# A change to a kernel

A Trainium2 kernel in raw Bass. Each change is traced through the code before it is run; then its result is given, and at the end why.

## The inputs

From the reference program:

~~~python
kernel_name = 'mk_conv_seq_d1_conv_nhwc256_r2_4ada1e'
~~~

The reference program's inputs, by name, type and shape:

~~~text
x: float32 [16, 32, 32, 128]
L0_conv_ln_gamma: float32 [128]
L0_conv_ln_beta: float32 [128]
L0_conv_mlp_w1: float32 [32, 4]
L0_conv_mlp_b1: float32 [32]
L0_conv_mlp_w2: float32 [4, 32]
L0_conv_mlp_b2: float32 [4]
L0_conv_in_w: float32 [256, 128]
L0_conv_in_b: float32 [256]
L0_conv_gru_wih_f: float32 [384, 256]
L0_conv_gru_whh_f: float32 [384, 128]
L0_conv_gru_bih_f: float32 [384]
L0_conv_gru_bhh_f: float32 [384]
L0_conv_gru_wih_b: float32 [384, 256]
L0_conv_gru_whh_b: float32 [384, 128]
L0_conv_gru_bih_b: float32 [384]
L0_conv_gru_bhh_b: float32 [384]
L0_conv_out_w: float32 [128, 256]
L0_conv_out_b: float32 [128]
~~~

## The kernel

This version passes the check below. Parts that the changes do not touch are left out, as marked.

~~~python
from contextlib import ExitStack
import concourse.bass as bass
from concourse import mybir
P = 128
B, H, WD, C = 16, 32, 32, 128
L = H * WD
DI = 2 * C
HID = 128
TB = 8
NBLK = L // TB
# ... lines 11 to 16 stand in the diff
I32 = mybir.dt.int32
ALU = mybir.AluOpType
# ... lines 19 to 26 stand in the diff
C_IND = C_ONES + P
C_END = C_IND + 2 * P
def shape_constants():
# ... lines 30 to 36 stand in the diff
    for i in range(H):
        src = min(max((i + 0.5) * (H + 2) / H - 0.5, 0.0), H + 1)
        lo = int(np.floor(src))
        w = src - lo
        for k, v in ((lo, 1.0 - w), (min(lo + 1, H + 1), w)):
            row = k - 1
            row = -row if row < 0 else (2 * (H - 1) - row if row > H - 1 else row)
            t[row, C_RESIZE + i] += v
        t[:, C_WLO + i] = 1.0 - w
        t[:, C_WHI + i] = w
        edge = 2.0 if i in (0, H - 1) else 3.0
        for k in range(4):
            t[i, C_POOLH + 4 * k + k] = edge / (9.0 * H * WD)
        t[:, C_POOLW + i] = edge
    t[:, C_ONES:C_ONES + P] = 1.0
    ind = t[:, C_IND:C_IND + 2 * P].reshape(P, TB, 2, B)
    for part in range(3):
        for d in range(2):
            ind[2 * part + d, :, d, :] = 1.0
    t[:, C_IND:C_IND + 2 * P] = ind.reshape(P, 2 * P)
    return t
def build(nc, x, gamma, beta, w1t, b1, w2t, b2, in_w, in_b, wiht, whht, bih, bhh, outwt, out_b, consts, out):
    ctx = ExitStack()
    def sb(name, shape, dt=F32):
        return ctx.enter_context(nc.sbuf_tensor(name, shape, dt))
    def sem(name):
        return ctx.enter_context(nc.semaphore(name))
    seq = sb("seq", [P, L, B])
# ... lines 65 to 82 stand in the diff
    whh = sb("whh", [P, 2, 3 * HID])
    wsplit = sb("wsplit", [P, 3, 2, 3 * HID], BF16)
    wcomb = sb("wcomb", [P, 2, 3 * HID])
    outw = sb("outw", [P, 2, C])
    brow = sb("brow", [1, 3, 2, 4 * HID])
    bsplit = sb("bsplit", [1, 3, 2 * 4 * HID + C], BF16)
    bias6 = sb("bias6", [6, 4 * HID], BF16)
    obrow = sb("obrow", [1, 2, C])
    obias = sb("obias", [3, C], BF16)
    ones3 = sb("ones3", [3, P], BF16)
    mlp1 = sb("mlp1", [4, 32])
# ... lines 94 to 101 stand in the diff
    scores = sb("scores", [4, B])
    hid1 = sb("hid1", [32, B])
    lg = sb("lg", [B, 16])
    diag = sb("diag", [B, B])
    mask = sb("mask", [P, B], I32)
    rev = sb("rev", [P, 2, TB, B])
    hist = sb("hist", [P, 2, 2, B, TB])
    state = sb("state", [P, RING, 3 * COLS])
    resid = sb("resid", [P, 2, COLS])
    low = sb("low", [P, 2, COLS], BF16)
    rpair = sb("rpair", [P, 2, 2 * COLS])
    ztrip = sb("ztrip", [P, 2, 3 * COLS])
    bank = [ctx.enter_context(nc.psum_tensor(f"bank{i}", [P, 512], F32)) for i in range(8)]
# ... lines 115 to 134 stand in the diff
    gray_mm = sem("gray_mm")
    gray_set = sem("gray_set")
    diff_mm = sem("diff_mm")
    gradh_set = sem("gradh_set")
    rows_mm = sem("rows_mm")
    gradv_set = sem("gradv_set")
    cols_set = sem("cols_set")
    pooled_set = sem("pooled_set")
# ... lines 143 to 151 left out
    select_done = sem("select_done")
# ... lines 153 to 157 left out
    update_ready = sem("update_ready")
    cand_pre = sem("cand_pre")
    cand_ready = sem("cand_ready")
    state_ready = sem("state_ready")
    resid_ready = sem("resid_ready")
    low_ready = sem("low_ready")
    neg_ready = sem("neg_ready")
# ... lines 165 to 195 stand in the diff
        def load_tiles(k, q, wait):
            if wait is not None:
                sp.wait_ge(y_used, wait)
            for kk in (k, k * -1 + (NBLK - 1)):
                sp.dma_start(tiles[:, bass.ds(kk, 1), :].rearrange("p a c -> p (a c)"),
# ... lines 201 to 206 stand in the diff
        with sp.Fori(NBLK // 4, NBLK // 2) as i:
            for q in range(2):
                for d in range(2):
                    k = i * 2 + q
                    kk = k if d == 0 else k * -1 + (NBLK - 1)
                    sp.wait_ge(y_used, i * 4 + (2 * q + d + 1))
# ... lines 213 to 242 stand in the diff
        g.memset(resid[:, :, :], 0.0).then_inc(init_done, 1)
        g.memset(low[:, :, :], 0.0).then_inc(init_done, 1)
# ... lines 245 to 251 stand in the diff
                            bsplit[0:1, k, d * 4 * HID:(d + 1) * 4 * HID]).then_inc(bias_rows, 16)
            g.dma_start(obias[k:k + 1, :], bsplit[0:1, k, 8 * HID:8 * HID + C]).then_inc(bias_rows, 16)
        def reorder(k, q, wait):
            g.wait_ge(state_ready, (k + 1) * TB)
            if wait:
                g.wait_ge(y_ready, k - 1)
            g.sem_inc(blocks_counted, 1)
            for d in range(2):
                h = state[:, q * TB:(q + 1) * TB, :].rearrange("p s (d b k) -> p s d b k", d=2, k=3)[:, :, d, :, 2]
                if d == 0:
                    ins = g.tensor_copy(hist[:, q, d], h.rearrange("p s b -> p b s"))
                else:
                    for s in range(TB):
                        ins = g.tensor_copy(hist[:, q, d, :, TB - 1 - s], h[:, s, :])
            ins.then_inc(hist_ready, 1)
        def reverse(k, q):
            for s in range(TB):
                ins = g.tensor_copy(rev[:, q, s, :], seq[:, bass.ds(k * -TB + (L - 1 - s), 1), :].rearrange("c a b -> c (a b)"))
            ins.then_inc(rev_ready, 1)
        g.wait_ge(select_done, 1)
        for q in range(2):
            reverse(q, q)
# ... lines 274 to 279 stand in the diff
                reverse(i * 2 + (q + 2), q)
        for q in range(2):
# ... lines 282 to 314 stand in the diff
        def body(base):
            for r in range(RING):
                q, s, e = r // TB, r % TB, r % 2
                turn = base + (r + 1)
                act.wait_ge(reset_pre, turn)
                act.activation(rpair[:, e, :].rearrange("p (d n k) -> p d n k", d=2, k=2)[:, :, :, 1],
                               R[q][:, s * COLS:(s + 1) * COLS].rearrange("p (d b) -> p d b", d=2), ACT.Sigmoid).then_inc(reset_ready, 1)
                act.wait_ge(update_pre, turn)
                act.activation(ztrip[:, e, :].rearrange("p (d n k) -> p d n k", d=2, k=3)[:, :, :, 2],
                               Z[q][:, s * COLS:(s + 1) * COLS].rearrange("p (d b) -> p d b", d=2), ACT.Sigmoid, scale=-1.0).then_inc(update_ready, 1)
                act.wait_ge(cand_pre, turn)
                act.activation(state[:, (r - 1) % RING, :].rearrange("p (n k) -> p n k", k=3)[:, :, 0],
                               cand[:, e * 2 * COLS:(e + 1) * 2 * COLS].rearrange("p (n k) -> p n k", k=2)[:, :, 1],
                               ACT.Tanh).then_inc(cand_ready, 1)
        body(0)
        with act.Fori(1, L // RING) as i:
            body(i * RING)
# ... lines 332 to 337 stand in the diff
                nc.tensor.matmul(bank[4 + d][:, 0:3 * HID], inw[:, k, :], wih[:, d, k, :],
                                 start=(k == 0), stop=(k == DI // P - 1))
            for k in range(DI // P):
# ... lines 341 to 367 stand in the diff
        pe.wait_ge(gradh_set, 1)
# ... lines 369 to 377 stand in the diff
        pe.wait_ge(hid_set, 1)
        nc.tensor.matmul(bank[5][0:B, 0:4], hid1[:, :], mlp2[:, :], start=True, stop=True).then_inc(logits_mm, 1)
        pe.wait_ge(diag_set, 1)
        nc.tensor.matmul(bank[4][:, 0:B], con[0:B, C_ONES:C_ONES + P], diag[:, :], start=True, stop=True).then_inc(mask_mm, 1)
        def mm(o, w, m, start=False):
            return nc.tensor.matmul(o, w, m, start=start, stop=True, skip_group_check=True)
        def nx(q):
            return NX[q][:, :].rearrange("p (s d b k) -> p s d b k", s=TB, d=2, k=2)
        def gate(banks, q):
            return banks[q][:, 0:TB * COLS].rearrange("p (s d b) -> p s d b", s=TB, d=2)
        def fill_bias(q, which):
            if which in (G_R, G_Z):
                bk = (R if which == G_R else Z)[q]
                return mm(bk[:, 0:2 * TB * B], bias6[:, which * HID:(which + 1) * HID],
                          ind[:, :], start=True)
            k = 0 if which == G_HN else 1
            return mm(NX[q][:, k::2], bias6[:, which * HID:(which + 1) * HID],
                      ind[:, :], start=(which == G_HN))
        def fill_input(q, kblk, g, d):
            src = seq[:, bass.ds(kblk * TB, TB), :] if d == 0 else rev[:, q]
            w = wcomb[:, d, g * HID:(g + 1) * HID]
            if g == G_N:
                return mm(nx(q)[:, :, d, :, 1], w, src)
            return mm(gate(R if g == G_R else Z, q)[:, :, d, :], w, src)
# ... lines 402 to 404 left out
        def fill(q, kblk, items, rev_turn=None):
            if rev_turn is not None:
# ... lines 407 to 412 left out
        def project(q, d):
            return mm(Y[:, d * C:(d + 1) * C], hist[:, q, d].rearrange("p b s -> p (b s)"), outw[:, d, :],
                      start=(d == 0))
        def project_forward(q):
            project(q, 0)
            return mm(Y[:, 0:C], ones3[:, :], obias[:, :])
        def step(base, r):
            q, s, e = r // TB, r % TB, r % 2
            prev = (r - 1) % RING
            h0 = state[:, prev, :].bitcast(BF16).rearrange("p (d b k) -> p d b k", d=2, k=6)[:, :, :, 5]
            h1 = resid[:, 1 - e, :].bitcast(BF16).rearrange("p (d b k) -> p d b k", d=2, k=2)[:, :, :, 1]
            h2 = low[:, 1 - e, :].rearrange("p (d b) -> p d b", d=2)
            def dst(g, d):
                if g == G_N:
                    return nx(q)[:, s, d, :, 0]
                return gate(R if g == G_R else Z, q)[:, s, d, :]
            def run(g, d, k, hp):
                return mm(dst(g, d), wsplit[:, k, d, g * HID:(g + 1) * HID], hp[:, d, :])
            step0 = isinstance(base, int) and base + r == 0
            if not step0:
                pe.wait_ge(state_ready, base + r)
            for g, ks in ((G_R, 3), (G_N, EARLY_N)):
                for d in range(2):
                    for k in range(ks):
                        run(g, d, k, h0)
            if not step0:
                pe.wait_ge(resid_ready, base + r)
            for d in range(2):
                for k in range(2):
                    run(G_R, d, k, h1)
            if not step0:
                pe.wait_ge(low_ready, base + r)
            for d in range(2):
                ins = run(G_R, d, 0, h2)
            ins.then_inc(reset_pre, 1)
            for d in range(2):
                for k in range(EARLY_N, 3):
                    run(G_N, d, k, h0)
                for k in range(2):
                    run(G_N, d, k, h1)
                ins = run(G_N, d, 0, h2)
            ins.then_inc(hn_ready, 1)
            for d in range(2):
                for k in range(3):
                    run(G_Z, d, k, h0)
                for k in (0, 1):
                    run(G_Z, d, k, h1)
                ins = run(G_Z, d, 0, h2)
            ins.then_inc(update_pre, 1)
        def body(base, kblk, first=False, last=False):
            for r in range(RING):
                q, s = r // TB, r % TB
                step(base, r)
                if not (last and q == 1):
                    fill(1 - q, kblk + (q + 1), FILL[s], kblk + (q + 2) if s == FIRST_BACKWARD else None)
                if s == TB - 1 and not (first and q == 0):
                    if not (first and q == 1):
                        pe.wait_ge(y_used, (kblk + (q - 1)) * 2)
                    pe.wait_ge(hist_ready, kblk + q)
                    project_forward(1 - q)
                if s == 0 and not (first and q == 0) and not (first and q == 1):
# ... lines 474 to 485 stand in the diff
        project(0, 1).then_inc(y_ready, 1)
        pe.wait_ge(y_used, 2 * (NBLK - 1))
        pe.wait_ge(hist_ready, NBLK)
        project_forward(1)
        project(1, 1).then_inc(y_ready, 1)
    @block.vector
    def _(dve):
        v = nc.vector
        links = [0]
        def link(ins):
            links[0] += 1
            ins.then_inc(link_v, 1)
# ... lines 498 to 569 stand in the diff
        link(v.tensor_tensor(gt[:, :, :], gray[:, 2:WD + 2, :], gray[:, 0:WD, :], ALU.subtract))
        absolute(gh[:, :, :], gt[:, :, :]).then_inc(gradh_set, 1)
        dve.wait_ge(gradh_set, 1)
        dve.wait_ge(diff_mm, 1)
        link(v.tensor_copy(gt[:, :, :].rearrange("h w b -> h (w b)"), bank[5][0:H, :]))
        link(absolute(gv[:, 1:WD + 1, :], gt[:, :, :]))
        link(v.tensor_copy(gv[:, 0, :], gv[:, 2, :]))
        link(v.tensor_copy(gv[:, WD + 1, :], gv[:, WD - 1, :]))
        half = WD // 2
        def weights(col, w0):
            return con[0:H, col + w0:col + w0 + half].unsqueeze(2).to_broadcast([H, half, B])
        for lo, w0 in ((0, 0), (half + 1, half)):
            dst = g4[:, 1, w0:w0 + half, :]
            link(v.tensor_tensor(gt[:, w0:w0 + half, :], gv[:, lo:lo + half, :], weights(C_WLO, w0), ALU.mult))
            link(v.tensor_tensor(dst, gv[:, lo + 1:lo + 1 + half, :], weights(C_WHI, w0), ALU.mult))
# ... lines 585 to 599 stand in the diff
        v.tensor_scalar(hid1[:, :], bank[4][0:32, 0:B], mlpb1[:, 0:1], 0.0, ALU.add, ALU.max).then_inc(hid_set, 1)
        dve.wait_ge(logits_mm, 1)
        link(v.tensor_tensor(lg[:, 0:4], bank[5][0:B, 0:4], mlpb2[:, :], ALU.add))
        link(v.tensor_reduce(lg[:, 13:14], lg[:, 0:4], AX, ALU.max))
        v.tensor_scalar(lg[:, 12:13], lg[:, 13:14], -1.0, None, ALU.mult).then_inc(logits_set, 1)
        dve.wait_ge(exp_set, 1)
        link(v.tensor_reduce(lg[:, 14:15], lg[:, 4:8], AX, ALU.add))
        link(v.reciprocal(lg[:, 15:16], lg[:, 14:15]))
        link(v.tensor_scalar(lg[:, 8:12], lg[:, 4:8], lg[:, 15:16], None, ALU.mult))
        link(v.tensor_scalar(lg[:, 4:5], lg[:, 8:9], lg[:, 9:10], None, ALU.is_lt))
        link(v.tensor_scalar(lg[:, 5:7], lg[:, 10:12], lg[:, 9:10], None, ALU.is_le))
        link(v.tensor_tensor(lg[:, 7:8], lg[:, 5:6], lg[:, 6:7], ALU.mult))
        link(v.tensor_tensor(lg[:, 7:8], lg[:, 7:8], lg[:, 4:5], ALU.mult))
        v.tensor_scalar(diag[:, :], con[0:B, C_IDENT:C_IDENT + B], lg[:, 7:8], None, ALU.mult).then_inc(diag_set, 1)
# ... lines 614 to 621 stand in the diff
            dve.wait_ge(tile_in[landed[0]], landed[1])
# ... lines 623 to 635 stand in the diff
                dve.wait_ge(neg_ready, base + r)
            v.tensor_tensor_scan(state[:, r, :], ztrip[:, e, :], state[:, prev, :], 0.0,
                                 ALU.mult, ALU.add).then_inc(state_ready, 1)
            new = state[:, r, :].rearrange("p (n k) -> p n k", k=3)
            hi = state[:, r, :].bitcast(BF16).rearrange("p (n k) -> p n k", k=6)[:, :, 5]
            dve.wait_ge(state_ready, turn)
            v.tensor_tensor(resid[:, e, :], new[:, :, 2], hi, ALU.subtract).then_inc(resid_ready, 1)
            dve.wait_ge(resid_ready, turn)
            v.tensor_tensor(low[:, e, :], resid[:, e, :],
# ... lines 645 to 654 stand in the diff
        with dve.Fori(1, NBLK // 4) as i:
            body(i * RING, i * 2, False, ((0, i * 32), (1, i * 32)))
        with dve.Fori(NBLK // 4, NBLK // 2) as i:
            body(i * RING, i * 2, False, ((0, 8 * NBLK), (1, 8 * NBLK)))
        for k in (NBLK - 2, NBLK - 1):
            for d in range(2):
                add_output(k, d, k + 1, (k % 2, 8 * NBLK))
    ctx.close()
def kernel(x, L0_conv_ln_gamma, L0_conv_ln_beta, L0_conv_mlp_w1, L0_conv_mlp_b1, L0_conv_mlp_w2, L0_conv_mlp_b2,
# ... lines 664 to 674 left out
    arrays = {
        "x": x, "gamma": column(L0_conv_ln_gamma), "beta": column(L0_conv_ln_beta),
        "w1t": turned(L0_conv_mlp_w1), "b1": column(L0_conv_mlp_b1), "w2t": turned(L0_conv_mlp_w2), "b2": np.asarray(L0_conv_mlp_b2)[None, :],
        "in_w": L0_conv_in_w, "in_b": turned(np.asarray(L0_conv_in_b).reshape(DI // P, P)),
        "wiht": turned(both(L0_conv_gru_wih_f, L0_conv_gru_wih_b)),
        "whht": turned(both(L0_conv_gru_whh_f, L0_conv_gru_whh_b)),
        "bih": both(L0_conv_gru_bih_f, L0_conv_gru_bih_b)[:, None, :],
        "bhh": both(L0_conv_gru_bhh_f, L0_conv_gru_bhh_b)[:, None, :],
        "outwt": turned(L0_conv_out_w), "out_b": np.asarray(L0_conv_out_b)[None, :], "consts": shape_constants(),
# ... lines 684 to 686 left out
    for name, a in arrays.items():
        a = np.ascontiguousarray(a)
        fed[f"in_{name}"] = a
        aps.append(nc.dram_tensor(f"in_{name}", a.shape, mybir.dt.from_np(a.dtype), kind="ExternalInput").ap())
    aps.append(nc.dram_tensor("out", (B, H, WD, C), F32, kind="ExternalOutput").ap())
# ... lines 692 to 694 left out
~~~

## The check

Each version is built for the chip and then run in the instruction-level simulator with its race detector on. The run must end, and the outputs must be finite and agree with the reference within bounds. A version can fail by a data race, a semaphore race, a deadlock, NaN or inf, wrong values, a read of memory that it has not written, or a refusal by the build. The simulator fills memory that was never written with NaN and refuses most reads of bytes that still belong to an earlier tile. The race detector takes semaphore waits and drains, with what follows from them, as order. Queue order serves between TensorE's matmuls and transposes, except in the row-tile case below; on another engine it does not order a compute instruction's write after an earlier compute instruction's read, whatever the distance. It also counts as data races, when nothing orders them, two engines on one PSUM bank and 32-partition quadrant, reads included; two matmuls from different row tiles of one tiling mode into one bank and quadrant; and two Pool instructions in which different Q7 cores both read or both write the same 16 partitions, the cores being counted from each operand's start partition. A wait on an engine's compute instruction covers its earlier compute instructions. Most reads of SBUF or PSUM bytes last written under another tensor's name are refused, padding included.

## Change 1, to the kernel above

~~~diff
--- before.py
+++ after.py
@@ -11,6 +11,9 @@
 RING = 2 * TB
 COLS = 2 * B
 TPP = L // P
+EDGE = 4 * TB
+SLOTS = 4
+JA = 2
 EPS = 1e-5
 F32 = mybir.dt.float32
 BF16 = mybir.dt.bfloat16
@@ -19,8 +22,13 @@
 ACT = mybir.ActivationFunctionType
 AX = mybir.AxisListType.X
 G_R, G_Z, G_N, G_HN = range(4)
-C_IDENT, C_SLIDE, C_DIFF, C_RESIZE, C_POOLH = 0, 128, 191, 223, 255
-C_WLO = 271
+C_IDENT = 0
+C_SELECT = C_IDENT + P
+C_MEAN = C_SELECT + P
+C_DIFF = C_MEAN + H
+C_RESIZE = C_DIFF + H
+C_POOLH = C_RESIZE + H
+C_WLO = C_POOLH + 16
 C_WHI = C_WLO + WD
 C_POOLW = C_WHI + WD
 C_ONES = C_POOLW + WD
@@ -30,7 +38,10 @@
     import numpy as np
     t = np.zeros((P, C_END), np.float32)
     t[:, C_IDENT:C_IDENT + P] = np.eye(P)
-    t[:, C_SLIDE + H - 1] = 1.0 / C
+    ppr = P // H
+    for p in range(P):
+        t[p, C_SELECT + (p % ppr) * H + p // ppr] = 1.0 / C
+    t[:, C_MEAN:C_MEAN + H] = 1.0 / C
     for i in range(1, H - 1):
         t[i + 1, C_DIFF + i] += 1.0
         t[i - 1, C_DIFF + i] -= 1.0
@@ -65,18 +76,20 @@
     big = sb("big", [P, L * B])
     seq_v = big[:, :].rearrange("c (t b) -> c t b", b=B)
     tiles = big[:, :].rearrange("p (k c) -> p k c", c=C)
-    xin = sb("xin", [P, 2, TPP, C])
-    xhat = sb("xhat", [P, 2, TPP, C])
-    stats = sb("stats", [P, 2, TPP, 6])
-    moments = sb("moments", [P, 2, TPP, 2])
-    std = sb("std", [P, 2, TPP])
-    rstd = sb("rstd", [P, 2, TPP])
-    shift = sb("shift", [P, 2, TPP])
+    xin = sb("xin", [P, SLOTS, TPP, C])
+    stats = sb("stats", [P, SLOTS, TPP, 6])
+    moments = sb("moments", [P, SLOTS, TPP, 2])
+    std = sb("std", [P, SLOTS, TPP])
+    rstd = sb("rstd", [P, SLOTS, TPP])
+    shift = sb("shift", [P, SLOTS, TPP])
+    gamma_row = sb("gamma_row", [P, C])
+    weighted = sb("weighted", [P, TPP, C])
+    gray_tok = sb("gray_tok", [P, B, TPP])
+    beta_mean = sb("beta_mean", [H, 1])
     gb = sb("gb", [P, 2])
     eps = sb("eps", [P, 1])
     con = sb("con", [P, C_END])
     ind = sb("ind", [6, 2 * P], BF16)
-    ones_bf = sb("ones_bf", [1, P], BF16)
     inw = sb("inw", [P, DI // P, C])
     inb = sb("inb", [P, DI // P])
     wih = sb("wih", [P, 2, DI // P, 3 * HID])
@@ -94,8 +107,8 @@
     mlpb1 = sb("mlpb1", [32, 1])
     mlp2 = sb("mlp2", [32, 4])
     mlpb2 = sb("mlpb2", [B, 4])
-    g4 = xin[0:H].rearrange("h q j c -> h (q j c)").rearrange("h (k w b) -> h k w b", k=4, b=B)
-    spare = xhat[0:H].rearrange("h q j c -> h (q j c)").rearrange("h (w b) -> h w b", b=B)
+    g4 = xin[0:H, 0:2].rearrange("h q j c -> h (q j c)").rearrange("h (k w b) -> h k w b", k=4, b=B)
+    spare = xin[0:H, 2:4].rearrange("h q j c -> h (q j c)").rearrange("h (w b) -> h w b", b=B)
     gray, gv, gh = spare[:, 0:WD + 2], spare[:, WD + 2:2 * WD + 4], spare[:, 2 * WD + 4:3 * WD + 4]
     gt = sb("gt", [H, WD, B])
     pooled = sb("pooled", [H, 4, B])
@@ -115,20 +128,24 @@
     R, Z, NX, Y = bank[0:2], bank[2:4], bank[4:6], bank[6]
     cand = bank[7]
     w_in = sem("w_in")
-    x_in0 = sem("x_in0")
-    x_in1 = sem("x_in1")
+    first_in = sem("first_in")
+    x_in = [sem(f"x_in{q}") for q in range(SLOTS)]
     stats_set = sem("stats_set")
     moments_set = sem("moments_set")
     std_set = sem("std_set")
     rstd_set = sem("rstd_set")
     shift_set = sem("shift_set")
-    xhat_set = sem("xhat_set")
+    xhat_act = sem("xhat_act")
+    xhat_pool = sem("xhat_pool")
+    gray_sum = sem("gray_sum")
+    beta_mm = sem("beta_mm")
+    select_rest = sem("select_rest")
+    fold_set = sem("fold_set")
+    link_g = sem("link_g")
     xT_set = sem("xT_set")
     seq_set = sem("seq_set")
-    seqv_set = sem("seqv_set")
     w_mm = sem("w_mm")
     link_v = sem("link_v")
-    bias_set = sem("bias_set")
     bias_rows = sem("bias_rows")
     cast_set = sem("cast_set")
     weights_set = sem("weights_set")
@@ -165,31 +182,61 @@
     hist_ready = sem("hist_ready")
     rev_ready = sem("rev_ready")
     images_counted = sem("images_counted")
+    tokens_counted = sem("tokens_counted")
     blocks_counted = sem("blocks_counted")
     y_ready = sem("y_ready")
     y_used = sem("y_used")
     tile_in0 = sem("tile_in0")
     tile_in1 = sem("tile_in1")
     out_done = sem("out_done")
-    x_in = (x_in0, x_in1)
     tile_in = (tile_in0, tile_in1)
     x_tok = x.rearrange("b h w c -> b (h w) c")
     out_tok = out.rearrange("b h w c -> b (h w) c")
     x_part = x_tok.rearrange("b (p j) c -> b p (j c)", j=TPP)
+    N_PARAM = 17
+    N_FIRST = 4
+    EARLY_N = 3
+    def ahead(rnd, q, o):
+        return rnd + (q + o) // SLOTS, (q + o) % SLOTS, rnd * SLOTS + (q + o + 1)
     block = ctx.enter_context(nc.Block())
     @block.sync
     def _(sp):
-        def load_image(b, q, wait):
-            if wait is not None:
-                sp.wait_ge(xhat_set, wait)
+        def load_image(rnd, q, wait):
+            b = rnd * SLOTS + q
+            if wait:
+                sp.wait_ge(gray_sum, b + (1 - SLOTS))
+                sp.wait_ge(xT_set, b * 2 + (2 - 2 * SLOTS))
             sp.dma_start(xin[:, q].rearrange("p j c -> p (j c)"),
                          x_part[bass.ds(b, 1)].rearrange("a p n -> (a p) n") if not isinstance(b, int) else x_part[b]
                          ).then_inc(x_in[q], 16)
-        load_image(0, 0, None)
-        load_image(1, 1, None)
-        with sp.Fori(1, B // 2) as i:
-            for q in range(2):
-                load_image(i * 2 + q, q, i * 2 + (q - 1))
+        load_image(0, 0, False)
+        load_image(0, 1, False)
+        for dst, src in ((con[:, :], consts), (gb[:, 0:1], gamma), (gb[:, 1:2], beta),
+                         (gamma_row[:, :], gamma.rearrange("c a -> a c").to_broadcast((P, C)))):
+            sp.dma_start(dst, src).then_inc(first_in, 16)
+        load_image(0, 2, False)
+        load_image(0, 3, False)
+        params = (
+            (inw[:, :, :], in_w.rearrange("(k p) c -> p k c", p=P)),
+            (inb[:, :], in_b),
+            (wih[:, 0], wiht[0].rearrange("(k p) m -> p k m", p=P)),
+            (wih[:, 1], wiht[1].rearrange("(k p) m -> p k m", p=P)),
+            (whh[:, 0], whht[0]), (whh[:, 1], whht[1]),
+            (outw[:, 0], outwt[0:HID]), (outw[:, 1], outwt[HID:2 * HID]),
+            (mlp1[:, :], w1t), (mlpb1[:, :], b1), (mlp2[:, :], w2t),
+            (mlpb2[:, :], b2.to_broadcast((B, 4))),
+            (brow[0:1, 1, 0, 0:3 * HID], bih[0]), (brow[0:1, 1, 1, 0:3 * HID], bih[1]),
+            (brow[0:1, 2, 0, 0:3 * HID], bhh[0]), (brow[0:1, 2, 1, 0:3 * HID], bhh[1]),
+            (obrow[0:1, 0, :], out_b),
+        )
+        assert len(params) == N_PARAM
+        for q in range(SLOTS):
+            load_image(1, q, True)
+            for dst, src in params[q * 5:q * 5 + 5]:
+                sp.dma_start(dst, src).then_inc(w_in, 16)
+        with sp.Fori(2, B // SLOTS) as i:
+            for q in range(SLOTS):
+                load_image(i, q, True)
         sp.wait_ge(select_done, 1)
         def tile_rows(t, k):
             return t[:, bass.ds(k * TB, TB), :]
@@ -201,6 +248,7 @@
                              tile_rows(x_tok, kk)).then_inc(tile_in[q], 16)
         load_tiles(0, 0, None)
         load_tiles(1, 1, None)
+        sp.wait_ge(select_rest, 1)
         with sp.Fori(1, NBLK // 4) as i:
             for q in range(2):
                 load_tiles(i * 2 + q, q, i * 4 + (2 * q - 2))
@@ -213,30 +261,9 @@
                     sp.dma_start(tile_rows(out_tok, kk),
                                  tiles[:, bass.ds(kk, 1), :].rearrange("p a c -> p (a c)")).then_inc(out_done, 16)
         sp.wait_ge(out_done, 16 * NBLK)
-    N_PARAM = 20
-    EARLY_N = 3
     N_INIT = 7
     @block.gpsimd
     def _(g):
-        n = 0
-        for dst, src in (
-            (con[:, :], consts), (gb[:, 0:1], gamma),
-            (gb[:, 1:2], beta),
-            (inw[:, :, :], in_w.rearrange("(k p) c -> p k c", p=P)),
-            (inb[:, :], in_b),
-            (wih[:, 0], wiht[0].rearrange("(k p) m -> p k m", p=P)),
-            (wih[:, 1], wiht[1].rearrange("(k p) m -> p k m", p=P)),
-            (whh[:, 0], whht[0]), (whh[:, 1], whht[1]),
-            (outw[:, 0], outwt[0:HID]), (outw[:, 1], outwt[HID:2 * HID]),
-            (mlp1[:, :], w1t), (mlpb1[:, :], b1), (mlp2[:, :], w2t),
-            (mlpb2[:, :], b2.to_broadcast((B, 4))),
-            (brow[0:1, 1, 0, 0:3 * HID], bih[0]), (brow[0:1, 1, 1, 0:3 * HID], bih[1]),
-            (brow[0:1, 2, 0, 0:3 * HID], bhh[0]), (brow[0:1, 2, 1, 0:3 * HID], bhh[1]),
-            (obrow[0:1, 0, :], out_b),
-        ):
-            g.dma_start(dst, src).then_inc(w_in, 16)
-            n += 1
-        assert n == N_PARAM
         g.memset(rpair[:, :, :], 0.0).then_inc(init_done, 1)
         g.memset(ztrip[:, :, :], 0.0).then_inc(init_done, 1)
         g.memset(state[:, :, :], 0.0).then_inc(init_done, 1)
@@ -245,7 +272,47 @@
         g.wait_ge(init_done, 5)
         for q in range(2):
             g.memset(ztrip[:, q, :].rearrange("p (n e) -> p n e", e=3)[:, :, 1], 1.0).then_inc(init_done, 1)
-        g.wait_ge(bias_set, 1)
+        def normalise(rnd, q):
+            turn = ahead(rnd, q, 0)[2]
+            g.wait_ge(shift_set, turn)
+            g.sem_inc(tokens_counted, 1)
+            for j in range(JA, TPP):
+                ins = g.tensor_scalar(xin[:, q, j, :], xin[:, q, j, :], rstd[:, q, j:j + 1], shift[:, q, j:j + 1],
+                                      ALU.mult, ALU.add)
+            ins.then_inc(xhat_pool, 1)
+        g.wait_ge(first_in, 16 * N_FIRST)
+        for q in range(SLOTS):
+            normalise(0, q)
+        with g.Fori(1, B // SLOTS) as i:
+            for q in range(SLOTS):
+                normalise(i, q)
+        links = [0]
+        def link(ins):
+            links[0] += 1
+            ins.then_inc(link_g, 1)
+            g.wait_ge(link_g, links[0])
+        g.wait_ge(w_in, 16 * N_PARAM)
+        w_all = whh[:, :, :].rearrange("p d n -> p (d n)")
+        parts = [wsplit[:, k].rearrange("p d n -> p (d n)") for k in range(3)]
+        link(g.tensor_copy(parts[0], w_all))
+        link(g.tensor_tensor(w_all, w_all, parts[0], ALU.subtract))
+        link(g.tensor_copy(parts[1], w_all))
+        link(g.tensor_tensor(w_all, w_all, parts[1], ALU.subtract))
+        g.tensor_copy(parts[2], w_all).then_inc(weights_set, 1)
+        g.wait_ge(fold_set, 2)
+        for d in range(2):
+            link(g.tensor_tensor(brow[0:1, 0, d, 0:3 * HID], brow[0:1, 0, d, 0:3 * HID],
+                                 brow[0:1, 1, d, 0:3 * HID], ALU.add))
+            link(g.tensor_tensor(brow[0:1, 0, d, 0:2 * HID], brow[0:1, 0, d, 0:2 * HID],
+                                 brow[0:1, 2, d, 0:2 * HID], ALU.add))
+            link(g.tensor_copy(brow[0:1, 0, d, 3 * HID:4 * HID], brow[0:1, 2, d, 2 * HID:3 * HID]))
+        for src, at in ((brow[0:1, 0, :, :].rearrange("a d n -> a (d n)"), 0), (obrow[0:1, 0, :], 8 * HID)):
+            n = src.shape[-1]
+            for k in range(3):
+                link(g.tensor_copy(bsplit[0:1, k, at:at + n], src))
+                if k < 2:
+                    link(g.tensor_tensor(src, src, bsplit[0:1, k, at:at + n], ALU.subtract))
+        g.tensor_copy(ind[:, :], con[0:6, C_IND:C_IND + 2 * P]).then_inc(cast_set, 1)
         for k in range(3):
             for d in range(2):
                 g.dma_start(bias6[2 * k + d:2 * k + d + 1, :],
@@ -274,6 +341,7 @@
         for q in range(2):
             reorder(q, q, False)
             reverse(q + 2, q)
+        g.wait_ge(select_rest, 1)
         with g.Fori(1, NBLK // 2 - 1) as i:
             for q in range(2):
                 reorder(i * 2 + q, q, True)
@@ -282,33 +350,51 @@
             reorder(NBLK - 2 + q, q, True)
     @block.scalar
     def _(act):
-        def normalise(q, turn, first):
+        def deviation(rnd, q, o):
+            _, qo, turn = ahead(rnd, q, o)
             act.wait_ge(moments_set, turn)
-            act.activation(std[:, q, :], moments[:, q, :, 1], ACT.Sqrt, bias=eps[:, 0:1]).then_inc(std_set, 1)
-            act.wait_ge(shift_set, turn)
-            if not first:
-                act.wait_ge(xT_set, turn * 2 - 4)
-            for j in range(TPP):
-                ins = act.activation(xhat[:, q, j, :], xin[:, q, j, :], ACT.Identity,
+            act.activation(std[:, qo, :], moments[:, qo, :, 1], ACT.Sqrt, bias=eps[:, 0:1]).then_inc(std_set, 1)
+        def normalise(rnd, q):
+            act.wait_ge(shift_set, ahead(rnd, q, 0)[2])
+            for j in range(JA):
+                ins = act.activation(xin[:, q, j, :], xin[:, q, j, :], ACT.Identity,
                                      bias=shift[:, q, j:j + 1], scale=rstd[:, q, j:j + 1])
-            ins.then_inc(xhat_set, 1)
-        def evacuate(b, q, turn):
+            ins.then_inc(xhat_act, 1)
+        def evacuate(rnd, q):
+            _, q1, turn = ahead(rnd, q, -1)
             for half in range(2):
                 act.wait_ge(xT_set, turn * 2 + (half - 1))
-                dst = seq[:, :, :].rearrange("c (p j) b -> c j p b", j=TPP)[:, 4 * half:4 * half + 4, :, bass.ds(b, 1)]
-                act.activation(dst.rearrange("c j p b -> c j (p b)"),
-                               bank[2 * q + half][:, :].rearrange("c (j p) -> c j p", j=4), ACT.Identity,
-                               bias=gb[:, 1:2], scale=gb[:, 0:1]).then_inc(seq_set, 1)
+                src = bank[2 * (q1 % 2) + half]
+                dst = seq[:, :, :].rearrange("c (p j) b -> c j p b", j=TPP)[:, 4 * half:4 * half + 4, :, bass.ds(turn - 1, 1)]
+                act.activation(dst.rearrange("c j p b -> c j (p b)"), src[:, :].rearrange("c (j p) -> c j p", j=4),
+                               ACT.Identity, bias=gb[:, 1:2], scale=gb[:, 0:1])
+                dst = seq_v.rearrange("c (m j h) b -> c j h m b", m=WD // TPP, j=TPP)[
+                    :, 4 * half:4 * half + 4, :, :, bass.ds(turn - 1, 1)].rearrange("c j h m b -> c j h (m b)")
+                act.activation(dst, src[:, :].rearrange("c (j h m) -> c j h m", j=4, m=WD // TPP),
+                               ACT.Identity, bias=gb[:, 1:2], scale=gb[:, 0:1]).then_inc(seq_set, 1)
+        def image(rnd, q, first=False, last=False):
+            normalise(rnd, q)
+            if not (first and q == 0):
+                evacuate(rnd, q)
+            if not (last and q >= SLOTS - 2):
+                deviation(rnd, q, 2)
         act.wait_ge(cast_set, 1)
-        normalise(0, 1, True)
-        normalise(1, 2, True)
-        act.wait_ge(w_in, 16 * N_PARAM)
-        evacuate(0, 0, 1)
-        with act.Fori(1, B // 2) as i:
-            for q in range(2):
-                normalise(q, i * 2 + (q + 1), False)
-                evacuate(i * 2 + (q - 1), 1 - q, i * 2 + q)
-        evacuate(B - 1, 1, B)
+        deviation(0, 0, 0)
+        deviation(0, 0, 1)
+        act.wait_ge(first_in, 16 * N_FIRST)
+        for q in range(SLOTS):
+            image(0, q, first=True)
+        with act.Fori(1, B // SLOTS - 1) as i:
+            for q in range(SLOTS):
+                image(i, q)
+        for q in range(SLOTS):
+            image(B // SLOTS - 1, q, last=True)
+        evacuate(B // SLOTS, 0)
+        act.wait_ge(w_mm, 1)
+        for d in range(2):
+            act.copy(wcomb[:, d, :], bank[4 + d][:, 0:3 * HID])
+        for d in range(2):
+            act.copy(brow[0:1, 0, d, 0:3 * HID], bank[6 + d][0:1, 0:3 * HID]).then_inc(fold_set, 1)
         act.wait_ge(logits_set, 1)
         act.activation(lg[:, 4:8], lg[:, 0:4], ACT.Exp, bias=lg[:, 12:13]).then_inc(exp_set, 1)
         act.wait_ge(init_done, N_INIT)
@@ -332,6 +418,24 @@
     @block.tensor
     def _(pe):
         identity = con[:, C_IDENT:C_IDENT + P]
+        def transposes(rnd, q, first=False):
+            turn = ahead(rnd, q, 0)[2]
+            for half in range(2):
+                if half == 0:
+                    pe.wait_ge(xhat_pool, turn)
+                    pe.wait_ge(xhat_act, turn)
+                if not (first and q < 2):
+                    pe.wait_ge(seq_set, turn * 2 + (half - 5))
+                for j in range(4):
+                    ins = nc.tensor.transpose(bank[2 * (q % 2) + half][:, j * P:(j + 1) * P],
+                                              xin[:, q, 4 * half + j, :], identity)
+                ins.then_inc(xT_set, 1)
+        pe.wait_ge(first_in, 16 * N_FIRST)
+        for q in range(SLOTS):
+            transposes(0, q, True)
+        with pe.Fori(1, B // SLOTS) as i:
+            for q in range(SLOTS):
+                transposes(i, q)
         pe.wait_ge(w_in, 16 * N_PARAM)
         for d in range(2):
             for k in range(DI // P):
@@ -341,27 +445,12 @@
                 ins = nc.tensor.matmul(bank[6 + d][0:1, 0:3 * HID], inb[:, k:k + 1], wih[:, d, k, :],
                                        start=(k == 0), stop=(k == DI // P - 1))
         ins.then_inc(w_mm, 1)
-        def transposes(q, turn, first):
-            pe.wait_ge(xhat_set, turn)
-            for half in range(2):
-                if not first:
-                    pe.wait_ge(seqv_set, turn * 2 + (half - 5))
-                for j in range(4):
-                    ins = nc.tensor.transpose(bank[2 * q + half][:, j * P:(j + 1) * P],
-                                              xhat[:, q, 4 * half + j, :], identity)
-                ins.then_inc(xT_set, 1)
-        transposes(0, 1, True)
-        transposes(1, 2, True)
-        with pe.Fori(1, B // 2) as i:
-            for q in range(2):
-                transposes(q, i * 2 + (q + 1), False)
-        pe.wait_ge(seq_set, 2 * B)
-        pe.wait_ge(weights_set, 2)
-        for h in range(H):
-            ins = nc.tensor.matmul(bank[4][0:H, :], con[:, C_SLIDE + H - 1 - h:C_SLIDE + 2 * H - 1 - h],
-                                   seq[:, h * WD:(h + 1) * WD, :].rearrange("c t b -> c (t b)"),
-                                   start=(h == 0), stop=(h == H - 1))
-        ins.then_inc(gray_mm, 1)
+        pe.wait_ge(fold_set, 2)
+        pe.wait_ge(gray_sum, B)
+        for k in range(P // H):
+            nc.tensor.matmul(bank[4][0:H, k * P:(k + 1) * P], con[:, C_SELECT + k * H:C_SELECT + (k + 1) * H],
+                             gray_tok[:, :, :].rearrange("p b j -> p (b j)"), start=True, stop=True)
+        nc.tensor.matmul(bank[5][0:H, 0:1], con[:, C_MEAN:C_MEAN + H], gb[:, 1:2], start=True, stop=True).then_inc(gray_mm, 1)
         pe.wait_ge(gray_set, 1)
         nc.tensor.matmul(bank[5][0:H, :], con[0:H, C_DIFF:C_DIFF + H],
                          gray[:, 1:WD + 1, :].rearrange("h w b -> h (w b)"), start=True, stop=True).then_inc(diff_mm, 1)
@@ -369,9 +458,9 @@
         nc.tensor.matmul(bank[4][0:H, :], con[0:H, C_RESIZE:C_RESIZE + H],
                          gh[:, :, :].rearrange("h w b -> h (w b)"), start=True, stop=True).then_inc(rows_mm, 1)
         pe.wait_ge(pooled_set, 1)
-        for k in range(4):
+        for k, at in enumerate((0, 1, 3, 2)):
             ins = nc.tensor.matmul(bank[5][0:4, 0:B], con[0:H, C_POOLH + 4 * k:C_POOLH + 4 * k + 4],
-                                   pooled[:, k, :], start=(k == 0), stop=(k == 3))
+                                   pooled[:, at, :], start=(k == 0), stop=(k == 3))
         ins.then_inc(scores_mm, 1)
         pe.wait_ge(scores_set, 1)
         nc.tensor.matmul(bank[4][0:32, 0:B], mlp1[:, :], scores[:, :], start=True, stop=True).then_inc(hid_mm, 1)
@@ -474,12 +563,13 @@
                     project(q, 1).then_inc(y_ready, 1)
         pe.wait_ge(bias_rows, 16 * 9)
         pe.wait_ge(cast_set, 2)
-        pe.wait_ge(weights_set, 2)
+        pe.wait_ge(weights_set, 1)
         pe.wait_ge(select_done, 1)
         pe.wait_ge(init_done, N_INIT)
         for items in FILL:
             fill(0, 0, items, 1)
         body(0, 0, first=True)
+        pe.wait_ge(select_rest, 1)
         with pe.Fori(1, L // RING - 1) as i:
             body(i * RING, i * 2)
         body(L - RING, NBLK - 2, last=True)
@@ -498,72 +588,62 @@
             dve.wait_ge(link_v, links[0])
         link(v.memset(ones3[:, :], 1.0))
         v.memset(eps[:, :], EPS).then_inc(cast_set, 1)
-        def statistics(q, turn, landed, first):
-            dve.wait_ge(x_in[q], landed)
-            if not first:
-                dve.wait_ge(std_set, turn - 2)
-                dve.wait_ge(xhat_set, turn - 2)
+        def statistics(rnd, q, o):
+            r1, q1, turn = ahead(rnd, q, o)
+            dve.wait_ge(x_in[q1], r1 * 16 + 16)
             for j in range(TPP):
-                ins = v.bn_stats(out=stats[:, q, j, :], in_=xin[:, q, j, :])
+                ins = v.bn_stats(out=stats[:, q1, j, :], in_=xin[:, q1, j, :])
             ins.then_inc(stats_set, 1)
             dve.wait_ge(stats_set, turn)
             dve.sem_inc(images_counted, 1)
             for j in range(TPP):
-                ins = v.bn_aggr(out=moments[:, q, j, :], in_=stats[:, q, j, :])
+                ins = v.bn_aggr(out=moments[:, q1, j, :], in_=stats[:, q1, j, :])
             ins.then_inc(moments_set, 1)
+        def scales(rnd, q, o):
+            _, q1, turn = ahead(rnd, q, o)
             dve.wait_ge(std_set, turn)
-            v.reciprocal(rstd[:, q, :], std[:, q, :]).then_inc(rstd_set, 1)
+            v.reciprocal(rstd[:, q1, :], std[:, q1, :]).then_inc(rstd_set, 1)
             dve.wait_ge(rstd_set, turn)
             dve.wait_ge(moments_set, turn)
-            v.scalar_tensor_tensor(out=shift[:, q, :], in0=moments[:, q, :, 0], scalar=-1.0, in1=rstd[:, q, :],
+            v.scalar_tensor_tensor(out=shift[:, q1, :], in0=moments[:, q1, :, 0], scalar=-1.0, in1=rstd[:, q1, :],
                                    op0=ALU.mult, op1=ALU.mult).then_inc(shift_set, 1)
-        def evacuate_columns(b, q, turn):
-            hp = WD // TPP
-            for half in range(2):
-                dve.wait_ge(seq_set, turn * 2 + (half - 1))
-                dst = seq_v.rearrange("c (m j h) b -> c j h m b", m=hp, j=TPP)[
-                    :, 4 * half:4 * half + 4, :, :, bass.ds(b, 1)].rearrange("c j h m b -> c j h (m b)")
-                v.tensor_scalar(dst, bank[2 * q + half][:, :].rearrange("c (j h m) -> c j h m", j=4, m=hp),
-                                gb[:, 0:1], gb[:, 1:2], ALU.mult, ALU.add).then_inc(seqv_set, 1)
-        statistics(0, 1, 16, True)
-        statistics(1, 2, 16, True)
-        dve.wait_ge(w_in, 16 * N_PARAM)
-        evacuate_columns(0, 0, 1)
-        with dve.Fori(1, B // 2) as i:
-            for q in range(2):
-                statistics(q, i * 2 + (q + 1), i * 16 + 16, False)
-                evacuate_columns(i * 2 + (q - 1), 1 - q, i * 2 + q)
-        evacuate_columns(B - 1, 1, B)
-        w_all = whh[:, :, :].rearrange("p d n -> p (d n)")
-        parts = [wsplit[:, k].rearrange("p d n -> p (d n)") for k in range(3)]
-        link(v.tensor_copy(parts[0], w_all))
-        link(v.tensor_tensor(w_all, w_all, parts[0], ALU.subtract))
-        link(v.tensor_copy(parts[1], w_all))
-        link(v.tensor_tensor(w_all, w_all, parts[1], ALU.subtract))
-        v.tensor_copy(parts[2], w_all).then_inc(weights_set, 1)
-        dve.wait_ge(w_mm, 1)
-        for d in range(2):
-            ins = v.tensor_copy(wcomb[:, d, :], bank[4 + d][:, 0:3 * HID])
-        ins.then_inc(weights_set, 1)
-        for d in range(2):
-            link(v.tensor_tensor(brow[0:1, 0, d, 0:3 * HID], bank[6 + d][0:1, 0:3 * HID],
-                                 brow[0:1, 1, d, 0:3 * HID], ALU.add))
-            link(v.tensor_tensor(brow[0:1, 0, d, 0:2 * HID], brow[0:1, 0, d, 0:2 * HID],
-                                 brow[0:1, 2, d, 0:2 * HID], ALU.add))
-            link(v.tensor_copy(brow[0:1, 0, d, 3 * HID:4 * HID], brow[0:1, 2, d, 2 * HID:3 * HID]))
-        for src, at in ((brow[0:1, 0, :, :].rearrange("a d n -> a (d n)"), 0), (obrow[0:1, 0, :], 8 * HID)):
-            n = src.shape[-1]
-            for k in range(3):
-                link(v.tensor_copy(bsplit[0:1, k, at:at + n], src))
-                if k < 2:
-                    link(v.tensor_tensor(src, src, bsplit[0:1, k, at:at + n], ALU.subtract))
-        v.tensor_copy(ind[:, :], con[0:6, C_IND:C_IND + 2 * P]).then_inc(bias_set, 1)
-        dve.wait_ge(bias_set, 1)
-        v.tensor_copy(ones_bf[:, :], con[0:1, C_ONES:C_ONES + P]).then_inc(cast_set, 1)
+        def gray_sums(rnd, q):
+            _, q1, turn = ahead(rnd, q, -1)
+            dve.wait_ge(xhat_act, turn)
+            dve.wait_ge(xhat_pool, turn)
+            if not (isinstance(rnd, int) and turn == 1):
+                dve.wait_ge(gray_sum, turn - 1)
+            for j in range(TPP):
+                ins = v.scalar_tensor_tensor(out=weighted[:, j, :], in0=xin[:, q1, j, :], scalar=1.0, in1=gamma_row[:, :],
+                                             op0=ALU.mult, op1=ALU.mult,
+                                             accum_out=gray_tok[:, bass.ds(turn - 1, 1), j:j + 1].rearrange("p a b -> p (a b)"))
+            ins.then_inc(gray_sum, 1)
+        def image(rnd, q, first=False, last=False):
+            if not (last and q >= SLOTS - 2):
+                statistics(rnd, q, 2)
+            if not (first and q == 0):
+                gray_sums(rnd, q)
+            if not (last and q == SLOTS - 1):
+                scales(rnd, q, 1)
+        statistics(0, 0, 0)
+        statistics(0, 0, 1)
+        scales(0, 0, 0)
+        dve.wait_ge(first_in, 16 * N_FIRST)
+        for q in range(SLOTS):
+            image(0, q, first=True)
+        with dve.Fori(1, B // SLOTS - 1) as i:
+            for q in range(SLOTS):
+                image(i, q)
+        for q in range(SLOTS):
+            image(B // SLOTS - 1, q, last=True)
+        gray_sums(B // SLOTS, 0)
         def absolute(dst, src):
             return v.scalar_tensor_tensor(out=dst, in0=src, scalar=-1.0, in1=src, op0=ALU.mult, op1=ALU.max)
         dve.wait_ge(gray_mm, 1)
-        link(v.tensor_copy(gray[:, 1:WD + 1, :].rearrange("h w b -> h (w b)"), bank[4][0:H, :]))
+        link(v.tensor_copy(beta_mean[:, :], bank[5][0:H, 0:1]))
+        link(v.tensor_scalar(gray[:, 1:WD + 1, :].rearrange("h (k j) b -> h k b j", j=TPP),
+                             bank[4][0:H, :].rearrange("h (k b j) -> h k b j", b=B, j=TPP),
+                             beta_mean[:, 0:1], None, ALU.add))
         v.tensor_copy(gray[:, 0, :], gray[:, 2, :])
         v.tensor_copy(gray[:, WD + 1, :], gray[:, WD - 1, :]).then_inc(gray_set, 1)
         dve.wait_ge(gray_set, 1)
@@ -585,15 +665,15 @@
             link(v.tensor_tensor(dst, dst, gt[:, w0:w0 + half, :], ALU.add))
         dve.wait_ge(rows_mm, 1)
         link(v.tensor_copy(g4[:, 0].rearrange("h w b -> h (w b)"), bank[4][0:H, :]))
-        link(v.tensor_tensor(g4[:, 2], g4[:, 0], g4[:, 1], ALU.add))
-        link(v.tensor_scalar(g4[:, 2], g4[:, 2], 0.5, None, ALU.mult))
-        link(v.tensor_tensor(g4[:, 3], g4[:, 0], g4[:, 1], ALU.subtract))
-        link(absolute(g4[:, 3], g4[:, 3]))
+        link(v.tensor_tensor(g4[:, 2], g4[:, 0], g4[:, 1], ALU.subtract))
+        link(absolute(g4[:, 2], g4[:, 2]))
         poolw = con[0:H, C_POOLW:C_POOLW + WD].unsqueeze(2).to_broadcast([H, WD, B])
-        for k in range(4):
+        for k in range(3):
             ins = v.tensor_tensor(g4[:, k], g4[:, k], poolw, ALU.mult)
         link(ins)
-        v.tensor_reduce(pooled[:, :, :], g4[:, :, :, :].rearrange("h k w b -> h k b w"), AX, ALU.add).then_inc(pooled_set, 1)
+        link(v.tensor_reduce(pooled[:, 0:3, :], g4[:, 0:3, :, :].rearrange("h k w b -> h k b w"), AX, ALU.add))
+        link(v.tensor_tensor(pooled[:, 3, :], pooled[:, 0, :], pooled[:, 1, :], ALU.add))
+        v.tensor_scalar(pooled[:, 3, :], pooled[:, 3, :], 0.5, None, ALU.mult).then_inc(pooled_set, 1)
         dve.wait_ge(scores_mm, 1)
         v.tensor_copy(scores[:, :], bank[5][0:4, 0:B]).then_inc(scores_set, 1)
         dve.wait_ge(hid_mm, 1)
@@ -614,8 +694,11 @@
         dve.wait_ge(mask_mm, 1)
         link(v.tensor_copy(mask[:, :], bank[4][:, 0:B]))
         dve.wait_ge(seq_set, 2 * B)
-        dve.wait_ge(seqv_set, 2 * B)
-        v.copy_predicated(seq[:, :, :], mask[:, :].unsqueeze(1).to_broadcast([P, L, B]), seq_v).then_inc(select_done, 1)
+        def select(t0, t1):
+            return v.copy_predicated(seq[:, t0:t1, :], mask[:, :].unsqueeze(1).to_broadcast([P, t1 - t0, B]),
+                                     seq_v[:, t0:t1, :])
+        select(0, EDGE)
+        select(L - EDGE, L).then_inc(select_done, 1)
         dve.wait_ge(init_done, N_INIT)
         def add_output(j, d, ready, landed):
             dve.wait_ge(y_ready, ready)
@@ -623,13 +706,17 @@
             kk = j if d == 0 else j * -1 + (NBLK - 1)
             t = tiles[:, bass.ds(kk, 1), :].rearrange("p a c -> p (a c)")
             v.tensor_tensor(t, Y[:, d * C:(d + 1) * C], t, ALU.add).then_inc(y_used, 1)
-        def step(base, r):
+        def step(base, r, selecting):
             q, s, e, prev = r // TB, r % TB, r % 2, (r - 1) % RING
             turn = base + (r + 1)
+            share = (L - 2 * EDGE) // RING
+            at = EDGE + r * share
             dve.wait_ge(reset_ready, turn)
             dve.wait_ge(hn_ready, turn)
             v.tensor_tensor_scan(cand[:, e * 2 * COLS:(e + 1) * 2 * COLS], rpair[:, e, :], NX[q][:, s * 2 * COLS:(s + 1) * 2 * COLS], 0.0,
                                  ALU.mult, ALU.add).then_inc(cand_pre, 1)
+            if selecting:
+                select(at, at + share * 2 // 5)
             dve.wait_ge(cand_ready, turn)
             dve.wait_ge(update_ready, turn)
             if not (isinstance(base, int) and base + r == 0):
@@ -645,10 +732,14 @@
                             resid[:, e, :].bitcast(BF16).rearrange("p (n k) -> p n k", k=2)[:, :, 1],
                             ALU.subtract).then_inc(low_ready, 1)
             v.tensor_scalar(new[:, :, 1], new[:, :, 2], -1.0, None, ALU.mult).then_inc(neg_ready, 1)
+            if selecting:
+                ins = select(at + share * 2 // 5, at + share)
+                if r == RING - 1:
+                    ins.then_inc(select_rest, 1)
         def body(base, kblk, first, landed):
             for r in range(RING):
                 q, s = r // TB, r % TB
-                step(base, r)
+                step(base, r, first)
                 if s in (3, 5) and not first:
                     add_output(kblk + (q - 2), s // 4, kblk + (q - 1), landed[q])
         body(0, 0, True, None)
~~~

### Trace

1. Hunks in order.
   - Constants: `EDGE=32`, `SLOTS=4`, `JA=2`; new `con` columns for select and mean.
   - SBUF: four-slot `xin` and statistics, `xhat` and `ones_bf` gone, new `gamma_row`, `weighted`, `gray_tok`, `beta_mean`; `g4` and `spare` both alias `xin`.
   - Semaphores: `first_in`, four `x_in`, `xhat_act`, `xhat_pool`, `gray_sum`, `beta_mm`, `fold_set`, `select_rest`, `link_g`, `tokens_counted`. `xhat_set`, `seqv_set` and `bias_set` go.
   - SP: parameters and four-slot image loads; `select_rest` before later tile loads.
   - Pool: normalises j 2..7 in place, splits weights and folds biases.
   - ACT: normalises j 0..1, writes both sequence layouts, copies `wcomb` and `brow`.
   - PE: transposes first, then weight matmuls, new gray matmuls on banks 4 and 5, permuted pooling.
   - DVE: statistics two images ahead, gray sums, three pooled planes, selection split into edges plus shares in 16 steps.

2. Does SBUF fit? `C_END` is 368+96+128+256 = 848 columns, 3392 bytes. Bytes per partition:
   - `seq` and `big` 131072, `xin` 16384, statistics group 1408: 148864.
   - `gamma_row` 512, `weighted` 4096, `gray_tok` 512, three small tensors 16: 154000.
   - `con` 3392, `ind` 512, `inw` 1024, `inb` 8, `wih` 6144, `whh` 3072, `wsplit` 4608, `wcomb` 3072, `outw` 1024: 176856.
   - `brow` 12288, `bsplit` 6912, `bias6` 1024, `obrow` 1024, `obias` and `ones3` 512, MLP tensors 164: 198780.
   - `gt` 2048, `pooled` 256, five small ones 320, `rev` 1024, `hist` 2048, `state` 6144, `resid` to `ztrip` 1664: 212284.

   The Trainium skill's SBUF page gives 224 less 16 KiB, 212992 bytes. The margin is 708 bytes. Rounding the tiny tensors to 32 bytes costs about 164. It fits, with some risk from any reserve of the builder.

3. Are the slots of `xin` reused safely? For b=4, SP waits `gray_sum` ≥ 1 and `xT_set` ≥ 2, so image 0 has been summed and both halves transposed. For b=15 the values are 12 and 24, image 11, the same slot 3. `gray_sums` itself waits `xhat_act` and `xhat_pool`, so both in-place writers are covered; `bn_stats` is an earlier DVE instruction. Each `x_in[q]` has one load in flight. Closed.

4. Statistics slots. DVE image b runs statistics turn b+3, gray turn b, scales turn b+2. Overwriting `stats` of turn b-1 follows the earlier `moments_set` wait. `moments` of turn b-1 was read by the shift operation; `gray_sums` turn b-1 waited `xhat_act`, which follows ACT's `shift_set` wait. `std` turn b+3 is written after ACT waited `shift_set` ≥ b+1. `rstd` and `shift` turn b+2 replace turn b-2, after DVE waited both xhat semaphores ≥ b. `weighted` is reused after `gray_sum, turn - 1`. No unordered reuse.

5. Can the pipeline lock? DVE image b waits for load b+2, which needs gray turn b-1, already issued, and transposes turn b-1. Those need normalisation b-1 and evacuation b-3; ACT reaches both before its image b-1. ACT deviation b+3 needs statistics b+3, which depends on nothing later of ACT. Ends: statistics turns 15 and 16 at b=12, 13; scales 16 at b=14; `gray_sums(4,0)` and `evacuate(4,0)` give turn 16, slot 3. The counts of turns reach 16, and `xT_set` and `seq_set` 32.

6. Banks 0..3. PE turn t, half h waits `seq_set` ≥ 2t+h-5: t=3 gives 1 and 2, the two halves of turn 1. The increment sits on the second activation, and a wait covers the first. DVE no longer reads these banks. `2 * (q1 % 2) + half` names the bank of the image transposed. The column layout maps p=4h+m, w=8m+j to position 32w+h, matching `(m j h)`.

7. Parameters. Slices of `params` are 5, 5, 5, 2 = 17. `first_in` counts 4 DMAs, 64. PE waits `w_in` before use; DVE reads `mlpb1` and `mlpb2` only after PE products. Pool waits `w_in` before `whh` and `brow`. `gamma_row` is a row of contiguous source elements repeated over partitions, legal as a source.

8. Could Pool's `cast_set` increment satisfy ACT's wait for 1, meant for `eps`? Pool increments after `fold_set` ≥ 2, which ACT raises after passing that wait. Only DVE can meet it. PE's wait for 2 needs both. `weights_set` is now one increment; `wcomb` is covered by PE's `fold_set` wait.

9. Folding. `w_mm` orders banks 4..7 before ACT's copies; `fold_set` 2 orders `brow` slot 0 before Pool and frees the banks for PE. Pool's dependent chains all use `link`, `bsplit` is complete before the nine DMAs, and every Pool operand here starts at partition 0, so cores match. ALU work on Pool is entirely in SBUF. Closed.

10. Gray values. Token 8p+j gives h=p//4, w=(p%4)*8+j. Matmul k selects p%4=k into row p//4, columns (b j), and the DVE view `(k b j)` writes `(k j) b`. Gamma is in the weighted sum, beta is the added mean. Four starts on disjoint columns of bank 4 clear bits, not data, by the skill's PSUM page. The sum relies on `accum_out` adding after two mult ops; ScalarE's page speaks of adding, but for this Vector instruction the Trainium skill does not say. Nothing printed contradicts an addition. All 128 `gray_tok` columns are written before `gray_sum` reaches 16.

11. Aliases. `spare` uses 100*16 = 1600 of 2048 floats in slots 2, 3; `g4` exactly slots 0, 1. Both are written after `gray_mm`, behind all transposes and gray sums. Same tensor name. Pooling is linear, so plane 3 as half of 0 plus 1 equals the former average; `(0, 1, 3, 2)` restores the order. The dependent operations are linked.

12. Selection. Edges are t 0..31 and 992..1023. SP overwrites tiles 0, 1, 126, 127, that is t 0..15 and 1008..1023, after `select_done`. PE in the first ring reads blocks 0..2, t up to 23. Pool reverses blocks 0..3, t 992..1023. Shares are 60: r=0 covers 32..91 (24 then 36), r=7 covers 452..511, r=15 covers 932..991. Nobody touches these bytes meanwhile. SP, Pool and PE each wait `select_rest` before going further.

13. Does `select_rest` lock? Step 15 needs `rev` blocks already made by Pool before its wait, and PE's first body before its wait. `reorder(1,1)` needs `state_ready` 16, issued before the second part of the last share. PE's `hist_ready` 1 precedes too. No cycle.

14. No fault found. The riskiest new access is the tile DMA into `big` while selection still reads it; `sp.wait_ge(select_rest, 1)` together with `EDGE = 4 * TB` closes it. Remaining doubt lies in the 708-byte margin and the accumulator's meaning. A pass is forecast.

Verdict before the run: it passes the check (chance of passing: 80 in 100).

### Result

The version passed the check.

## Why change 1 passed

A near version failed with a data race:

~~~text
RaceCondition: Single-core race (core 0)
WRITE(weighted) without proper synchronization with prior op WRITE(weighted) which is DVE instruction #71, but this WRITE is only synchronized with DVE instructions through #62.
Prior Instruction I-3536 : DVE TensorScalarPtr wait:S[xhat_pool]>=1 out=[dt.float32@weighted_set:[[128, 128], [1, 128]], dt.float32@gray_tok_set:[[128, 128], [1, 1]]] in=[dt.float32@xin_set:[[4096, 128], [1, 128]], 1, dt.float32@gamma_row_set:[[128, 128], [1, 128]]] op0=AluOpType.mult reverse0=False op1=AluOpType.mult reverse1=False apply_transpose=False is_tensor_scalar_addr=False is_scalar_tensor_tensor=True is_tensor_tensor_scan=False negate_second_output=False 
[cut]
~~~

From that version to this one:

~~~diff
--- before.py
+++ after.py
@@ -84,5 +84,5 @@
     shift = sb("shift", [P, SLOTS, TPP])
     gamma_row = sb("gamma_row", [P, C])
-    weighted = sb("weighted", [P, C])
+    weighted = sb("weighted", [P, TPP, C])
     gray_tok = sb("gray_tok", [P, B, TPP])
     beta_mean = sb("beta_mean", [H, 1])
@@ -612,6 +612,8 @@
             dve.wait_ge(xhat_act, turn)
             dve.wait_ge(xhat_pool, turn)
+            if not (isinstance(rnd, int) and turn == 1):
+                dve.wait_ge(gray_sum, turn - 1)
             for j in range(TPP):
-                ins = v.scalar_tensor_tensor(out=weighted[:, :], in0=xin[:, q1, j, :], scalar=1.0, in1=gamma_row[:, :],
+                ins = v.scalar_tensor_tensor(out=weighted[:, j, :], in0=xin[:, q1, j, :], scalar=1.0, in1=gamma_row[:, :],
                                              op0=ALU.mult, op1=ALU.mult,
                                              accum_out=gray_tok[:, bass.ds(turn - 1, 1), j:j + 1].rearrange("p a b -> p (a b)"))
~~~

The place most easily broken is `weighted`, the discarded elementwise output of `gray_sums`. Eight Vector instructions per image write it, and no other printed line reads it.

In the near version all eight wrote `weighted[:, :]`, with no wait between them. The message names a `WRITE(weighted)` against an earlier `WRITE(weighted)`, DVE #71, while the later write is synchronised only through #62. The prior instruction carries `wait:S[xhat_pool]>=1`, so it is likely j=0 of turn 1. The later one is not named; likely it is j=1 of the same turn. The deciding rule comes from the message: issue order on the Vector queue did not order two writes of the same bytes.

Two lines keep this version right. `weighted = sb("weighted", [P, TPP, C])` with `out=weighted[:, j, :]` gives each j its own plane, so no two writes within a turn meet. `dve.wait_ge(gray_sum, turn - 1)` covers the next turn's rewrite of each plane: the increment sits on j=7, and a wait covers the earlier instructions. Only turn 1 skips it, having no predecessor. The last call, `gray_sums(B // SLOTS, 0)`, is turn 16 and waits for 15. The near version lacked both; either one alone is not run.

On a chip. No chip run of this version is shown, and a pass in the simulator leaves that open.

The trace in hindsight. The forecast was right. Step 4 decided it for this hazard: "`weighted` is reused after `gray_sum, turn - 1`". That closes the order between turns. The trace never says that the eight writes within a turn take separate planes through `weighted[:, j, :]`, which the likely pair in the message needs. Step 14 ranked the tile DMA into `big` as the riskiest access instead.

The recount agrees: 848 columns, 212284 bytes, margin 708 below the page's 212992, `gray_sum` 12 and `xT_set` 24 for b=15, shares of 60 ending at 991.

The result settles two open doubts for this check: the tensors fit, and with `accum_out` as used here the outputs agree with the reference within the bounds. Step 13 says that the `rev` blocks are ready; the PE wait for them is in left-out lines.

To carry over. When a fused Vector reduction is added in a loop, check its discarded elementwise output as a real write: each write needs its own bytes, or a wait or an explicit drain that covers the earlier write, both within one turn and from one turn to the next.
